# A change to a kernel

A Trainium2 kernel in raw Bass. Each change is traced through the code before it is run; then its result is given, and at the end why.

## The inputs

From the reference program:

~~~python
kernel_name = 'mk_seq_preln_d1_jaxref_r4_56402a'
_drawn_inputs = setup_inputs
def setup_inputs(seed: int=0):
    np.random.seed(seed)
    _w = jnp.asarray
    def _L0_attn_setup():
        import jax, jax.numpy as jnp
        import numpy as np
        EMBED_DIM = 512
        NUM_HEADS = 32
        HEAD_DIM = EMBED_DIM // NUM_HEADS
        BATCH = 2
        SEQ_LEN = 512
        key = jax.random.key(seed)
        ks = jax.random.split(key, 5)
        scale = 1.0 / np.sqrt(EMBED_DIM)
        x = jax.random.normal(ks[0], (BATCH, SEQ_LEN, EMBED_DIM), dtype=jnp.float32)
        Wq = jax.random.normal(ks[1], (EMBED_DIM, EMBED_DIM), dtype=jnp.float32) * scale
        Wk = jax.random.normal(ks[2], (EMBED_DIM, EMBED_DIM), dtype=jnp.float32) * scale
        Wv = jax.random.normal(ks[3], (EMBED_DIM, EMBED_DIM), dtype=jnp.float32) * scale
        Wo = jax.random.normal(ks[4], (EMBED_DIM, EMBED_DIM), dtype=jnp.float32) * scale
        return {'x': x, 'Wq': Wq, 'Wk': Wk, 'Wv': Wv, 'Wo': Wo}
    _L0_attn_in = _L0_attn_setup()
    def _L0_ffn_setup():
        import jax, jax.numpy as jnp
        import numpy as np
        HIDDEN = 512
        INTER = 1376
        LUT_SIZE = 16
        def _ghost_linear(x, idx, lut):
            w = lut[idx]
            return jnp.einsum('bsh,oh->bso', x, w)
        key = jax.random.key(seed)
        k_x, k_lut, k_g, k_u, k_d = jax.random.split(key, 5)
        x = jax.random.normal(k_x, (2, 1024, HIDDEN), dtype=jnp.float32)
        lut = jax.random.normal(k_lut, (LUT_SIZE,), dtype=jnp.float32) * 0.02
        gate_idx = jax.random.randint(k_g, (INTER, HIDDEN), 0, LUT_SIZE, dtype=jnp.int32)
        up_idx = jax.random.randint(k_u, (INTER, HIDDEN), 0, LUT_SIZE, dtype=jnp.int32)
        down_idx = jax.random.randint(k_d, (HIDDEN, INTER), 0, LUT_SIZE, dtype=jnp.int32)
        return {'x': x, 'lut': lut, 'gate_idx': gate_idx, 'up_idx': up_idx, 'down_idx': down_idx}
    _L0_ffn_in = _L0_ffn_setup()
    _d = {'L0_attn_x': _L0_attn_in['x'], 'L0_attn_Wq': _L0_attn_in['Wq'], 'L0_attn_Wk': _L0_attn_in['Wk'], 'L0_attn_Wv': _L0_attn_in['Wv'], 'L0_attn_Wo': _L0_attn_in['Wo'], 'L0_ffn_lut': _L0_ffn_in['lut'], 'L0_ffn_gate_idx': _L0_ffn_in['gate_idx'], 'L0_ffn_up_idx': _L0_ffn_in['up_idx'], 'L0_ffn_down_idx': _L0_ffn_in['down_idx']}
    _x0 = _d['L0_attn_x']
    _d['L0_attn_x'] = jax.random.normal(jax.random.fold_in(jax.random.key(seed), 1), (2, 2048, 512), dtype=_x0.dtype)
    del _x0
    return _d
def setup_inputs(seed=0):
    import zlib
    import numpy as np
    out = dict(_drawn_inputs(seed))
    spreads = {}
    factors = {}
    for name, (base, spread) in spreads.items():
        noise = np.random.default_rng([zlib.crc32(name.encode()), seed]).standard_normal(out[name].shape)
        drawn = base * np.exp(spread * noise) if base else spread * noise
        out[name] = jnp.asarray(drawn.astype(out[name].dtype))
    for name, factor in factors.items():
        out[name] = (out[name] * factor).astype(out[name].dtype)
    return out
~~~

## The kernel

This version passes the check below. Parts that the changes do not touch are left out, as marked.

~~~python
from contextlib import ExitStack
import concourse.bass as bass
from concourse import mybir
from concourse.alu_op_type import AluOpType as ALU
ACT = mybir.ActivationFunctionType
AX_X = mybir.AxisListType.X
F32 = mybir.dt.float32
F32R = mybir.dt.float32r
I16 = mybir.dt.int16
U16 = mybir.dt.uint16
I32 = mybir.dt.int32
U8 = mybir.dt.uint8
P = 128
EPS = 1e-5
KIB = 1024
def preln_attention_ghost_ffn(nc, x_in, wq_in, wk_in, wv_in, wo_in, lut_in, gate_in, up_in, down_in, out):
    B, S, D = x_in.shape
    I = gate_in.shape[0]
    LUT = lut_in.shape[0]
    K = D // P
    T = 4
    BT = T * P
    NG = B * S // BT
    GB = S // BT
    C = -(-I // P)
    HALF = LUT // 2
    HIGH_BIT = 3
    SCALE = 1.0 / float((D // 32) ** 0.5)
    def rows(c):
        return min(P, I - c * P)
    U = 3 * C
    NARROW = [slice(0, 1), slice(1, 2), slice(2, 4), slice(4, 6), slice(6, 8), slice(8, C)]
    MIRROR_ITEM = 2
    assert (D, K, C, NG, GB, LUT) == (512, 4, 11, 8, 4, 16)
    xb_dram = x_in.rearrange("b s d -> (b s) d").rearrange("(n p t) d -> n p t d", p=P, t=T)
    ob_dram = out.rearrange("b s d -> (b s) d").rearrange("(n p t) d -> n p t d", p=P, t=T)
    ctx = ExitStack()
    with ctx:
        base = 16512
        def at(name, kib, shape, dt):
            return nc.alloc_sbuf_tensor_at(name, shape, dt, offset=base + int(kib * KIB))
        def sem(name):
            return ctx.enter_context(nc.semaphore(name))
        w_at = [12 * c + (8 if c >= 4 else 0) for c in range(C)]
        w_hi = [at(f"w_hi{c}", w_at[c], [P, 3, D], F32R) for c in range(C)]
        w_lo = [at(f"w_lo{c}", w_at[c] + 6, [P, 3, D], F32R) for c in range(C)]
        x2t_hi = at("x2t_hi", 140, [P, K, BT], F32R)
        x2t_lo = at("x2t_lo", 148, [P, K, BT], F32R)
        m_hi = at("m_hi", 156, [P, K, D], F32R)
        m_lo = at("m_lo", 164, [P, K, D], F32R)
        x1 = [at("x1a", 48, [P, T, D], F32), at("x1b", 188, [P, T, D], F32)]
        h_hi = [at(f"h_hi{i}", 172 + 4 * i, [P, BT], F32R) for i in range(2)]
        h_lo = [at(f"h_lo{i}", 174 + 4 * i, [P, BT], F32R) for i in range(2)]
        h_gate = at("h_gate", 180, [P, BT], F32)
        h_full = at("h_full", 182, [P, BT], F32)
# ... lines 56 to 64 left out
        h_back = ([(at(f"h_back_hi{i}", 140 + 2 * i, [P, BT], F32R), at(f"h_back_lo{i}", 148 + 2 * i, [P, BT], F32R))
                   for i in range(4)] + [(h_hi[0], h_lo[0]), (h_hi[1], h_lo[1])]
                  + [(at("h_back_hi6", 180, [P, BT], F32R), at("h_back_lo6", 182, [P, BT], F32R))])
        xn_first = at("xn_first", 172, [P, T, D], F32)
# ... lines 69 to 87 left out
        picked = [at("picked0", 188, [P, D], F32), at("picked1", 190, [P, D], F32)]
        part = [at(f"part{i}", kib, [P, D], F32) for i, kib in enumerate((192, 194, 196, 198, 205.75))]
        high_bit = [at(f"high_bit{i}", 203 + i / 2, [P, D], U8) for i in range(2)]
        bit_mask = [at(f"bit_mask{i}", 200 + i / 2, [P, D], U8) for i in range(3)]
# ... lines 92 to 108 left out
        bank = [ctx.enter_context(nc.psum_tensor(f"bank{i}", [P, D], F32)) for i in range(8)]
        idx_dram = nc.dram_tensor("idx_scratch", (U, P, D), U8).ap()
        gate_dram = nc.dram_tensor("gate_scratch", (I, D), U16).ap()
        up_dram = nc.dram_tensor("up_scratch", (I, D), U16).ap()
        down_dram = nc.dram_tensor("down_scratch", (D, C * P), U16).ap()
        m_dram = nc.dram_tensor("m_scratch", (B, 2, P, K * D), F32).ap()
        h_dram = nc.dram_tensor("h_scratch", (C, 2, P, BT), F32).ap()
        second_dram = nc.dram_tensor("second_scratch", (P, T, D), F32).ap()
        x_planes_dram = nc.dram_tensor("x_planes_scratch", (T, 2 * P, D), U16).ap()
        x2_planes_dram = nc.dram_tensor("x2_planes_scratch", (T, 2 * P, D), U16).ap()
# ... lines 119 to 148 left out
        raw_o_loaded = [sem(f"raw_o_loaded{k}") for k in range(K)]
        raw_v_loaded = [sem(f"raw_v_loaded{k}") for k in range(K)]
        raw_hi_done = sem("raw_hi_done")
        raw_lo_done = sem("raw_lo_done")
        product_done = sem("product_done")
        product_hi = sem("product_hi")
        product_lo = sem("product_lo")
        smax_done = sem("smax_done")
        sbias_done = sem("sbias_done")
        sexp_done = sem("sexp_done")
        srec_done = sem("srec_done")
        m_stored = sem("m_stored")
        m_loaded = sem("m_loaded")
        x_loaded = [sem(f"x_loaded{i}") for i in range(2)]
        last_stored = sem("last_stored")
        x_split = sem("x_split")
        x_planes_stored = sem("x_planes_stored")
        x_planes_turned = [sem(f"x_planes_turned{i}") for i in range(2)]
        x_joined = sem("x_joined")
        x2_split = sem("x2_split")
        x2_planes_stored = [sem(f"x2_planes_stored{t}") for t in range(T)]
        x2_planes_turned = [sem(f"x2_planes_turned{t}") for t in range(T)]
        x2_joined = sem("x2_joined")
        out_stored = [sem(f"out_stored{i}") for i in range(2)]
        ln1_stats = sem("ln1_stats")
        ln1_done = sem("ln1_done")
        xt_turned = sem("xt_turned")
        xt_hi_done = sem("xt_hi_done")
        xt_lo_done = sem("xt_lo_done")
        second_loaded = sem("second_loaded")
        second_stored = sem("second_stored")
# ... lines 180 to 195 left out
        down_done = sem("down_done")
        last_down_done = sem("last_down_done")
        y_added = sem("y_added")
        GRAM, PROD, SCORE, TURN_V, MIX, FOLD = "gram", "prod", "score", "turn_v", "mix", "fold"
        groups = [(GRAM, 0), (GRAM, 1), (PROD, 0), (PROD, 1), (SCORE, 0), (SCORE, 1),
                  (TURN_V, 0), (MIX, 0), (FOLD, 0), (MIX, 1), (FOLD, 1)]
        number = {g: q for q, g in enumerate(groups)}
        LAST_ITEM = K * len(groups)
        WK, WQ, WO, WV = range(4)
        raws = [wk_in, wq_in]
        split_into = {WK: wa, WQ: wb, WO: wa}
        def raw_of(w, k):
            return raw_o[k] if w == WO else raw[(K * w + k) % 2]
        def product_bank(n):
            q = n // K
            return bank[4 * (q % 2 if q < number[(MIX, 1)] else 0) + n % K]
        def result_of(n):
            (name, b), m = groups[n // K], n % K
            if name == TURN_V:
                return [a[:, :, m * P:(m + 1) * P] for a in wb]
            pair = {GRAM: mat_x[b], SCORE: mat_x[b], PROD: mat_y[b], MIX: mat_y[b],
                    FOLD: (m_hi, m_lo) if b == 0 else mat_x[1]}[name]
            first = gram_first(m) if name == GRAM else 0
            return [a[:, m, first:] for a in pair]
        def as_result(n, tile):
            name, m = groups[n // K][0], n % K
            if name == TURN_V:
                return tile[:].rearrange("p (k d) -> p k d", k=K)
            return tile[:, gram_first(m):] if name == GRAM else tile[:]
        def gram_first(m):
            return P * min(m, K - 2)
        def is_score(n):
            return groups[n // K][0] == SCORE
        LEAVES = [1, 0, 3, 2, 5, 6, 7]
        LEAVES_AHEAD = 5
        OWN_LEAF = 4
        M_01, M_23, M_45, M_67, M_RY, M_WX = range(6)
        MERGES = 6
        def merge_count(u, which):
            return MERGES * u + which + 1
        def leaf_count(u, j):
            return len(LEAVES) * u + LEAVES.index(j) + 1
        def tile_of(u, j):
            one, five = (0, 4) if u % 2 == 0 else (4, 0)
            return picked[u % 2] if j == 0 else part[{1: one, 2: 1, 3: 2, 4: 3, 5: five, 6: one, 7: 2}[j]]
        def make_leaf(eng, u, j):
            eng.wait_ge(high_made, u + 1)
            if u and j in (1, 2, 3, 5):
                eng.wait_ge(merged, merge_count(u - 1, {1: M_45, 2: M_RY, 3: M_67, 5: M_WX}[j]))
            if u and j == 4:
                eng.wait_ge(picked_done, u)
            if j in (6, 7):
                eng.wait_ge(merged, merge_count(u, {6: M_01, 7: M_23}[j]))
            if j == 0 and u >= 2:
                eng.wait_ge(w_lo_done, u - 1)
            return tile_of(u, j)[:], high_bit[u % 2][:], lut_step[:, j:j + 1], lut[:, j:j + 1]
        timeline = []
        SETTLES = [(0, slice(0, 1)), (0, slice(1, T))] + [(g, slice(0, T)) for g in range(1, NG)]
        def settle(s):
            timeline.extend([("stats_mean", s), ("stats_var", s), ("rstd", s)])
        def normalised(n):
            timeline.extend([("norm", n), ("norm_low", n)])
        STRAIGHT = len(idx_in)
# ... lines 259 to 262 left out
        def index_steps(place):
            timeline.extend(("narrow", part_) for part_, at_ in enumerate(narrow_at) if at_ == place)
            timeline.extend(("idx_turn", u) for u, at_ in enumerate(turn_at) if at_ == place)
            timeline.extend(("idx", u) for u, at_ in enumerate(store_at) if at_ == place)
        MIRROR_AT = T * NG - 4
        AHEAD = 2
# ... lines 269 to 339 left out
        def prepare(b, kind, i):
            if kind == "T":
                timeline.extend([("turn", (b, i)), ("turn_high", (b, i)), ("turn_low", (b, i))])
            elif kind == "A":
                timeline.extend([("attend", (b, i)), ("add", (b, i))])
                if i == T - 1:
                    timeline.extend([("stats2", b), ("shift2", b), ("ln2", b)])
            elif kind == "X":
                timeline.extend([("x2", (b, i)), ("x2_high", (b, i)), ("x2_low", (b, i))])
# ... lines 349 to 370 left out
        ACT_LOOKS = (
# ... lines 372 to 378 left out
        DVE_LOOKS = (
# ... lines 380 to 387 left out
        def with_looks(counts, steps):
            for k, entry in enumerate(timeline):
                for _ in range(int(counts[k], 36) if k < len(counts) else 0):
                    next(steps)
                yield entry
            assert next(steps, None) is None
        pair_count = {item: i + 1 for i, item in enumerate(pair_order)}
        PAIRS = len(pair_order)
        second_down_count = {c: C + i + 1 for i, c in enumerate(second_down_order)}
        assert PAIRS == 2 * C and sorted(second_down_order) == list(range(C))
        ALTERNATE_FROM = pair_order.index((0, 5))
        assert all(b == 0 for b, c in pair_order[:ALTERNATE_FROM])
        def pair_bank(item):
            i = pair_count[item] - 1
            return bank[4:6] if i < ALTERNATE_FROM or (i - ALTERNATE_FROM) % 2 else bank[6:8]
        def same_before(item):
            i = pair_count[item] - 1
            if i <= ALTERNATE_FROM:
                return i if i < ALTERNATE_FROM else 0
            return i - 1 if i > ALTERNATE_FROM + 1 else ALTERNATE_FROM
        def back_slot(c):
            return c if c < 7 else c - 3
        def scale_of(g):
            return (rstd_kept[g], shift_kept[g]) if g < 2 else (rstd[g % 2], shift[g % 2])
        def times_stored(u):
            return 16 * (u // len(idx_wide) + 1)
# ... lines 414 to 428 left out
            def next(self):
                return None if self.last else Block(self.j, self.off + 1)
            def count(self, per, i):
                return per * self.n + (i + 1)
            def xt(self, t):
                return xt_second[t % 2] if self.second else xt
            def x2_bank(self, k):
                return bank[4 + k if self.first else 6 + k % 2]
        one_block = [Block(0, n) for n in range(3)]
        PREPARATION = {1: ["stats1"], 2: ["ln1", ("split", 0)], 3: [("split", 1), ("join", 0)],
                       4: [("split", 2), ("join", 1), ("attend", 0)], 5: [("split", 3), ("join", 2), ("attend", 1)],
                       6: [("join", 3), ("attend", 2)], 7: [("attend", 3), "stats2", "ln2", "split2"], 9: ["join2"]}
        def preparation(b, c):
            return [] if b.last else PREPARATION.get(c, [])
        def turned_count(b, t):
            return T * (b.n - 3) + t + 1
        def halves_of(tile):
            return tile.bitcast(U16).rearrange("p (d h) -> p h d", h=2)
        def m_count(b):
            return 32 if b.third else 32 * (b.n - 2)
        def norm_count(b, second):
            return NG + 2 if b.first else 2 * b.n + (9 if second else 8)
        def every_block(run):
            for n in range(2, NG):
                run(Block(0, n))
        blk = ctx.enter_context(nc.Block())
        @blk.sync
        def _(sp):
# ... lines 457 to 471 left out
            def load_raw(w, k):
                r = K * w + k
                if r >= 2:
                    sp.wait_ge(raw_lo_done, r - 1)
                sp.dma_start(raw[r % 2][:], raws[w][k * P:(k + 1) * P, :]).then_inc(raw_loaded[r % 2], 16)
            def load_gram(g):
                if g == 0:
                    for t in range(T):
                        sp.dma_start(xg[0][:, t, :], xb_dram[0][:, t, :]).then_inc(xg_first_loaded[t], 16)
                    return
                sp.dma_start(xg[g][:], xb_dram[g]).then_inc(xg_loaded[g], 16)
# ... lines 483 to 494 left out
                        for k in range(K):
                            sp.dma_start(raw_o[k][:], wo_in[k * P:(k + 1) * P, :]).then_inc(raw_o_loaded[k], 16)
                        sp.wait_ge(xg_normed, T * 7)
                        for k in range(K):
                            sp.dma_start(raw_v[k][:], wv_in[k * P:(k + 1) * P, :]).then_inc(raw_v_loaded[k], 16)
            sp.wait_ge(raw_lo_done, K * WV)
            sp.dma_start(x1[0][:], xb_dram[0]).then_inc(x_loaded[0], 16)
            def flat(tile):
                return tile[:].rearrange("p k d -> p (k d)").bitcast(F32)
            def load_x(b):
                sp.dma_start(x1[b.home][:], xb_dram[b.n]).then_inc(x_loaded[b.home], 16)
            def store(b):
                if b.last:
                    for t in range(T):
                        sp.wait_ge(y_added, b.count(T, t))
                        sp.dma_start(ob_dram[b.n][:, t, :], x1[b.home][:, t, :]).then_inc(last_stored, 16)
                    return
                sp.wait_ge(y_added, b.count(T, T - 1))
                sp.dma_start(ob_dram[b.n], x1[b.home][:]).then_inc(out_stored[b.home], 16)
            def reload_x(b):
                sp.wait_ge(out_stored[b.home], 16 * (b.j + (b.off - 2) // 2 if b.off % 2 == 0 else b.loads))
                load_x(b)
            def load_m(b):
                if not b.third:
                    sp.wait_ge(attn_done, T * b.n)
                    sp.wait_ge(x2_joined, T * (b.n - 3))
                for i, half in enumerate((m_hi, m_lo)):
                    sp.dma_start(flat(half), m_dram[0 if b.third else 1, i]).then_inc(m_loaded, 16)
            def turn_planes(b):
                def by_half(dram):
                    return dram.rearrange("(h p) d -> p h d", h=2)
# ... lines 526 to 538 left out
            def load_h(c):
                slot = back_slot(c)
                for i, half in enumerate(h_back[slot]):
                    sp.dma_start(half[:].bitcast(F32), h_dram[c, i]).then_inc(h_loaded[slot], 16)
# ... lines 543 to 573 left out
            sp.wait_ge(second_stored, 16)
            sp.dma_start(x1[0][:], second_dram).then_inc(second_back, 16)
            for c in range(7, C - 1):
                sp.wait_ge(down_done, second_down_count[c - 3])
                load_h(c)
            store(second)
            reload_x(Block(0, 3))
            for n in range(2, NG):
                b = Block(0, n)
                if not b.last:
                    turn_planes(b.next())
                store(b)
                if n + 2 < NG:
                    reload_x(Block(0, n + 2))
                    load_m(Block(0, n + 2))
            sp.wait_ge(out_stored[0], 16 * (NG // 2))
            sp.wait_ge(out_stored[1], 16 * (NG // 2 - 1))
            sp.wait_ge(last_stored, 16 * T)
        @blk.gpsimd
        def _(pool):
            pool.dma_start(lut[:], lut_in.rearrange("(a n) -> a n", a=1).to_broadcast([P, LUT])).then_inc(lut_loaded, 16)
            pool.memset(ident[:], 0.0).then_inc(const_made, 1)
            pool.wait_ge(const_made, 1)
            pool.affine_select(out=ident[:], in_=ident[:], compare_op=ALU.not_equal, fill=1.0, base=0,
                               pattern=[[-1, P]], channel_multiplier=1).then_inc(const_made, 1)
            pool.memset(power[:], -0.5).then_inc(power_made, 1)
            pool.wait_ge(power_made, 1)
            def narrow(part_):
                run, done = NARROW[part_], idx_narrowed[part_]
                span = slice(run.start * P, min(run.stop * P, I))
                for src, dst in ((gate_in, gate_dram), (up_in, up_dram)):
                    pool.dma_start(dst[span, :], src[span, :]).then_inc(done, 16)
                pool.dma_start(down_dram[:, span], down_in[:, span]).then_inc(done, 16)
                if run.stop == C:
                    pool.dma_start(down_dram[:, I:C * P], down_in[:, 0:C * P - I]).then_inc(done, 16)
            def store_idx(u):
                slot = u % len(idx_wide)
                pool.wait_ge(idx_turned[slot], times_stored(u))
                dst = idx_in[u][:] if u < STRAIGHT else idx_dram[u]
                pool.dma_start(dst, idx_wide[slot][:]).then_inc(idx_stored[slot], 16)
            def low(out_, whole, high):
                return pool.tensor_tensor(out_, whole, high.bitcast(F32), ALU.subtract)
            def root(n, scale, tiles=slice(0, T)):
                pool.wait_ge(var_made, n)
                pool.tensor_tensor(scale[:, tiles], var[:, tiles], power[:, tiles], ALU.pow).then_inc(rstd_made, 1)
            for stage, arg in timeline:
                if stage == "narrow":
                    narrow(arg)
                if stage == "idx":
                    store_idx(arg)
                if stage == "rstd":
                    g, tiles = SETTLES[arg]
                    root(arg + 1, scale_of(g)[0], tiles)
                if stage in ("stats1", "stats2"):
                    second = stage == "stats2"
                    root(norm_count(one_block[arg], second), rstd[second])
            def ffn(b):
                for c in range(C):
                    n = rows(c)
                    if c < C - 1:
                        pool.wait_ge(h_hi_done, b.count(C, c))
                        low(h_lo[c % 2][0:n, :], h_whole[c % 2][0:n, :], h_hi[c % 2][0:n, :]).then_inc(h_lo_done, 1)
                    for step in preparation(b, c):
                        if step in ("stats1", "stats2"):
                            second = step == "stats2"
                            root(norm_count(b.next(), second), rstd[second])
            every_block(ffn)
        @blk.scalar
        def _(act):
            def fetch_idx(u):
                act.wait_ge(idx_stored[u % len(idx_wide)], times_stored(u))
                act.dma_start(idx_in[u % 3][:], idx_dram[u]).then_inc(idx_back[u % 3], 16)
            def load_gram(g):
                if g >= 4:
                    act.wait_ge(xg_normed, T * (g - 3))
                act.dma_start(xg[g % 4][:], xb_dram[g]).then_inc(xg_loaded[g % 4], 16)
            def make_leaves(u, some):
                if u == 0:
                    act.wait_ge(step_made, 1)
                for j in some:
                    tile, high, step, entry = make_leaf(act, u, j)
                    act.activation(tile, high, ACT.Identity, bias=entry, scale=step).then_inc(leaf_made, 1)
                    yield
            def weight_high(u):
# ... lines 658 to 666 left out
                if u == 30:
                    act.wait_ge(second_stored, 16)
                act.copy(w_hi[c][:, kind, :], picked[u % 2][:]).then_inc(w_hi_done, 1)
            def look_up():
                yield from make_leaves(0, LEAVES[:LEAVES_AHEAD])
                for u in range(U):
                    yield from make_leaves(u, LEAVES[LEAVES_AHEAD:])
                    if u + 1 < U:
                        yield from make_leaves(u + 1, LEAVES[:LEAVES_AHEAD])
                    act.wait_ge(picked_done, u + 1)
                    if u + 3 < U:
                        fetch_idx(u + 3)
                        yield
                    weight_high(u)
                    yield
            def turn_first(step):
                b = one_block[0]
                if step == "x2":
                    act.wait_ge(product_done, K * (number[(MIX, 1)] + 1))
                    for k in range(K):
                        x2_high(b, k)
                elif step[0] == "ln1":
                    if step[1] == 0:
                        for u in range(U - len(idx_wide), U):
                            act.wait_ge(idx_stored[u % len(idx_wide)], times_stored(u))
                    normalise(b, 0, [step[1]])
# ... lines 693 to 707 left out
            def x_high(b, t):
                act.wait_ge(xt_turned, b.count(T, t))
                if b.first and t == 0:
                    act.wait_ge(raw_lo_done, K * WV)
                elif b.second:
                    if t >= 2:
                        act.wait_ge(attn_done, b.count(T, t - 2))
                elif b.third and t == 0:
                    act.wait_ge(down_done, second_down_count[C - 1])
                else:
                    act.wait_ge(attn_done, b.count(T, t - 1))
                act.copy(b.xt(t)[0][:].rearrange("p k s -> p (k s)"), bank[6][:]).then_inc(xt_hi_done, 1)
            def x2_high(b, k):
                act.wait_ge(x2_turned, b.count(K, k))
                if b.third and k == 0:
                    act.wait_ge(down_done, second_down_count[3])
                act.copy(b.x2t[0][:, k, :], b.x2_bank(k)[:]).then_inc(x2_hi_done, 1)
            for stage, arg in with_looks(ACT_LOOKS, look_up()):
# ... lines 726 to 773 left out
                if stage == "mirror":
                    (hi, lo), turned = mat_x[arg], bank[4 * arg:4 * arg + 3]
                    act.wait_ge(mirrored, arg + 1)
                    act.copy(hi[:, 2:K, 0:2 * P], turned[0][:].rearrange("p (k d) -> p k d", k=2))
# ... lines 778 to 797 left out
                if stage == "h_high":
# ... lines 799 to 807 left out
                    elif c == 0:
                        act.wait_ge(x2_turned, K)
                    into = h_kept[0] if b else h_hi[c % 2]
                    act.copy(into[0:n, :], h_full[0:n, :]).then_inc(h_hi_done, 1)
            def joined_high(b, t):
                act.wait_ge(x_joined, turned_count(b, t))
                act.wait_ge(attn_done, b.count(T, t - 1))
                act.copy(xt[0][:].rearrange("p k s -> p (k s)"), xn[:, t, :]).then_inc(xt_hi_done, 1)
            def joined2_high(b, k):
                act.copy(x2t_hi[:, k, :].rearrange("p (t s) -> p t s", t=T), xn[:, :, k * P:(k + 1) * P]).then_inc(x2_hi_done, 1)
            def ffn(b):
                for c in range(C):
                    n = rows(c)
                    act.wait_ge(gate_done, b.count(C, c))
                    act.wait_ge(down_done, b.count(C, c - 2 if c >= 2 else -1))
                    act.activation(h_silu[c % 2][0:n, :], bank[4][0:n, :], ACT.Silu).then_inc(silu_done, 1)
                    act.wait_ge(h_done, b.count(C, c))
                    act.copy(h_hi[c % 2][0:n, :], h_whole[c % 2][0:n, :]).then_inc(h_hi_done, 1)
                    for step in preparation(b, c):
                        if step == "ln1":
                            act.wait_ge(x2_lo_done, b.count(K, K - 1))
                            normalise(b.next(), 0)
                        elif step == "ln2":
                            act.wait_ge(xt_lo_done, b.next().count(T, T - 1))
                            normalise(b.next(), 1)
                        elif step[0] == "join":
                            joined_high(b.next(), step[1])
                if not b.last:
                    act.wait_ge(x2_joined, turned_count(b.next(), T - 1))
                    act.wait_ge(up_done, b.count(C, C - 1))
                    for k in range(K):
                        joined2_high(b.next(), k)
            every_block(ffn)
        @blk.tensor
        def _(pe):
            def products(out_, terms):
                last = None
                for i, ((lh, ll), (rh, rl)) in enumerate(terms):
                    for j, (a, b) in enumerate(((lh, rh), (ll, rh), (lh, rl))):
                        last = pe.matmul(out_, a, b, start=(i == 0 and j == 0), stop=(i == len(terms) - 1 and j == 2))
                return last
            def turn_x(b, t):
                pe.wait_ge(ln1_done, b.count(T, t))
                if b.first and t == 0:
                    pe.wait_ge(product_lo, K * (number[(MIX, 0)] + 1))
                elif b.third and t == 0:
                    pe.wait_ge(silu_done, PAIRS)
                elif t == 0:
                    pe.wait_ge(x2_lo_done, b.count(K, -1))
                else:
                    pe.wait_ge(xt_lo_done, b.count(T, t - 1))
                for k in range(K):
                    last = pe.transpose(bank[6][:, k * P:(k + 1) * P], b.xn[:, t, k * P:(k + 1) * P], ident[:])
                last.then_inc(xt_turned, 1)
            def attend(b, t):
# ... lines 863 to 871 left out
                hi, lo = b.xt(t)
                products(bank[7][:], [((hi[:, k, :], lo[:, k, :]), (m_hi[:, k, :], m_lo[:, k, :]))
                                      for k in range(K)]).then_inc(attn_done, 1)
            def turn_x2_by_tile(b):
                for t in range(T):
                    pe.wait_ge(ln2_done, b.count(T, t))
                    for k in range(K):
                        last = pe.transpose(b.x2_bank(k)[:, t * P:(t + 1) * P], b.xn[:, t, k * P:(k + 1) * P], ident[:])
                        if t == T - 1:
                            last.then_inc(x2_turned, 1)
            def turn_x2(b, k):
                if k == 0:
                    pe.wait_ge(ln2_done, b.count(T, T - 1))
                if k >= 2:
                    pe.wait_ge(x2_lo_done, b.count(K, k - 2))
                for t in range(T):
                    last = pe.transpose(b.x2_bank(k)[:, t * P:(t + 1) * P], b.xn[:, t, k * P:(k + 1) * P], ident[:])
                last.then_inc(x2_turned, 1)
            def gate_or_up(tile, c, kind, b, fresh=False):
                n = rows(c)
                for k in range(K):
                    if fresh:
                        pe.wait_ge(x2_lo_done, b.count(K, k))
                    wh, wl = (w[c][:, kind, k * P:k * P + n] for w in (w_hi, w_lo))
                    xh, xl = (x[:, k, :] for x in b.x2t)
                    for j, (a, x) in enumerate(((wh, xh), (wl, xh), (wh, xl))):
                        last = pe.matmul(tile[0:n, :], a, x, start=(k == 0 and j == 0), stop=(k == K - 1 and j == 2))
                return last
            def down_tile(t, c, h, start, stop):
                n, tokens = rows(c), slice(t * P, (t + 1) * P)
                hi, lo = (half[0:n, tokens] for half in h)
                w = w_hi[c][0:n, 2, :], w_lo[c][0:n, 2, :]
                for j, (a, x) in enumerate(((hi, w[0]), (lo, w[0]), (hi, w[1]))):
                    last = pe.matmul(bank[t][:], a, x, start=start and j == 0, stop=stop and j == 2)
                return last
            operands = {PROD: (mat_x, wa), SCORE: (wb, mat_y), MIX: (mat_x, wa), FOLD: (wb, mat_y)}
            before = {PROD: GRAM, SCORE: PROD, MIX: SCORE, FOLD: MIX}
            weight = {PROD: WK, SCORE: WQ, MIX: WO}
            pe.wait_ge(const_made, 2)
            for stage, arg in timeline:
                if stage == "gram":
                    i, batch = arg, arg // (T * GB)
                    pe.wait_ge(xg_lo_done, i + 1)
                    start, stop = i % (T * GB) == 0, i % (T * GB) == T * GB - 1
                    hi, lo = xg_hi[i % 4], xg_lo[i % 4]
                    for m in range(K):
                        rows_of, cols = slice(m * P, (m + 1) * P), slice(gram_first(m), D)
                        for j, (a, b) in enumerate(((hi, hi), (lo, hi), (hi, lo))):
                            last = pe.matmul(bank[4 * batch + m][:, cols], a[:, rows_of], b[:, cols],
                                             start=start and j == 0, stop=stop and j == 2)
                        if stop:
                            last.then_inc(product_done, 1)
                    if not stop:
                        last.then_inc(xg_used, 1)
                    elif i + 4 < T * NG:
                        pe.wait_ge(product_done, K * (batch + 1))
                        pe.sem_inc(xg_used, 1)
                if stage == "mirror":
# ... lines 930 to 932 left out
                    for i, half in enumerate(mat_x[b]):
                        source = half[:].bitcast(F32)
                        for j, (row, col) in enumerate(pairs):
                            pe.transpose(bank[4 * b + i][:, j * P:(j + 1) * P], source[:, row, col * P:(col + 1) * P], ident[:])
                        last = pe.transpose(bank[4 * b + 2][:, i * P:(i + 1) * P], source[:, 0, P:2 * P], ident[:])
                    last.then_inc(mirrored, 1)
                if stage == "product":
# ... lines 940 to 944 left out
                    if name == TURN_V:
# ... lines 946 to 948 left out
                        last.then_inc(product_done, 1)
                        continue
                    left, right = operands[name]
                    left = left[b] if name in (PROD, MIX) else left
# ... lines 953 to 978 left out
                if stage == "down":
                    b, c = arg
                    h = h_hi[c % 2], h_lo[c % 2]
                    if b == 0:
                        pe.wait_ge(h_lo_done, pair_count[arg])
# ... lines 984 to 991 left out
                        pe.wait_ge(h_loaded[slot], 32 * (2 if c >= 7 else 1))
                        h = h_back[slot]
                    start = c == (C - 1 if b else 0)
                    stop = c == (second_down_order[-1] if b else C - 1)
                    for t in range(T):
                        if b and start:
                            pe.wait_ge(y_added, t + 1)
                        last = down_tile(t, c, h, start, stop)
                    last.then_inc(down_done, 1)
            def ffn(b):
                def down(c):
                    pe.wait_ge(h_lo_done, b.count(C, c))
                    if c == 0:
                        pe.wait_ge(y_added, b.count(T, -1))
                    for t in range(T):
                        last = down_tile(t, c, (h_hi[c % 2], h_lo[c % 2]), c == 0, c == C - 1)
                        if b.last and c == C - 1:
                            last.then_inc(last_down_done, 1)
                    if not (b.last and c == C - 1):
                        last.then_inc(down_done, 1)
                for c in range(C):
                    for kind, done, read in ((0, gate_done, silu_done), (1, up_done, h_done)):
                        pe.wait_ge(read, b.count(C, c - 1))
                        gate_or_up(bank[4 + kind], c, kind, b, c == 0 and kind == 0).then_inc(done, 1)
                    for step in preparation(b, c):
                        if step[0] == "attend":
                            attend(b.next(), step[1])
                    if c:
                        down(c - 1)
                down(C - 1)
            every_block(ffn)
        @blk.vector
        def _(dve):
            def stats_of(x, t):
                dve.bn_stats(bn[:, t, :], x[:, t, :]).then_inc(bn_made, 1)
            def stats_mean(n, tiles=slice(0, T)):
                dve.wait_ge(bn_made, T * (n - 1) if tiles.stop == T else tiles.stop)
                dve.memset(unused[:], 0.0)
                for t in range(tiles.start, tiles.stop):
                    last = dve.bn_aggr(mv[:, t, :], bn[:, t, :])
                last.then_inc(mv_made, 1)
            def stats_var(n, tiles=slice(0, T)):
                dve.wait_ge(mv_made, n)
                dve.tensor_scalar(var[:, tiles], mv[:, tiles, 1], EPS, None, ALU.add).then_inc(var_made, 1)
            def stats_shift(n, scale, bias, done, tiles=slice(0, T)):
                dve.wait_ge(rstd_made, n)
                dve.scalar_tensor_tensor(out=bias[:, tiles], in0=mv[:, tiles, 0], scalar=-1.0, in1=scale[:, tiles], op0=ALU.mult,
                                         op1=ALU.mult).then_inc(done, 1)
            def merge(bit, keep, other):
                return dve.copy_predicated(keep[:], bit_mask[bit][:], other[:])
            def pairs_of(byte):
                return byte * 257
            def find_bit(u, bit):
                dve.tensor_scalar(bit_mask[bit][:].bitcast(I16), idx_in[u % 3][:].bitcast(I16), pairs_of(1 << bit),
                                  None, ALU.bitwise_and).then_inc(bits_found, 1)
            def find_high(u):
                if u < STRAIGHT:
                    dve.wait_ge(idx_stored[u], 16)
                else:
                    dve.wait_ge(idx_back[u % 3], 16 * (u // 3))
                dve.tensor_scalar(high_bit[u % 2][:].bitcast(I16), idx_in[u % 3][:].bitcast(I16), HIGH_BIT, pairs_of(1),
                                  ALU.logical_shift_right, ALU.bitwise_and).then_inc(high_made, 1)
            def low(out_, whole, high):
                return dve.tensor_tensor(out_, whole, high.bitcast(F32), ALU.subtract)
            def weight_low(u):
                c, kind = u // 3, u % 3
                dve.wait_ge(w_hi_done, u + 1)
                low(w_lo[c][:, kind, :], picked[u % 2][:], w_hi[c][:, kind, :]).then_inc(w_lo_done, 1)
            def look_up():
                find_high(0)
# ... lines 1062 to 1064 left out
                for u in range(U):
# ... lines 1066 to 1073 left out
                    tile, high, step, entry = make_leaf(dve, u, OWN_LEAF)
                    dve.tensor_scalar(tile, high, step, entry, ALU.mult, ALU.add).then_inc(own_leaf_made, 1)
                    yield
                    if u + 1 < U:
# ... lines 1078 to 1110 left out
            def x_low(b, t):
                dve.wait_ge(xt_hi_done, b.count(T, t))
                hi, lo = (a[:].rearrange("p k s -> p (k s)") for a in b.xt(t))
                dve.tensor_tensor(lo, bank[6][:], hi.bitcast(F32), ALU.subtract).then_inc(xt_lo_done, 1)
            def add_attention(b, t):
                dve.wait_ge(attn_done, b.count(T, t))
                dve.wait_ge(ln1_done, b.count(T, t))
                dve.tensor_tensor(b.x1[:, t, :], bank[7][:], b.x1[:, t, :], ALU.add).then_inc(x1_done, 1)
                if t:
                    dve.wait_ge(x1_done, b.count(T, t - 1))
                    stats_of(b.x1, t - 1)
            def x2_low(b, k):
                dve.wait_ge(x2_hi_done, b.count(K, k))
                hi, lo = b.x2t
                dve.tensor_tensor(lo[:, k, :], b.x2_bank(k)[:], hi[:, k, :].bitcast(F32), ALU.subtract).then_inc(x2_lo_done, 1)
            def add_y(b):
                if not b.last:
                    dve.wait_ge(down_done, b.count(C, C - 1))
                if b.second:
                    dve.wait_ge(second_back, 16)
                for t in range(T):
                    if b.last:
                        dve.wait_ge(last_down_done, t + 1)
                    dve.tensor_tensor(x1[b.home][:, t, :], bank[t][:], x1[b.home][:, t, :], ALU.add).then_inc(y_added, 1)
            def stats1(b):
                n = norm_count(b, False)
                dve.wait_ge(x_loaded[b.home], 16 * b.loads)
                dve.wait_ge(ln1_done, b.count(T, -1))
                for t in range(T):
                    stats_of(b.x1, t)
                stats_mean(n)
                stats_var(n)
                stats_shift(n, rstd[0], shift[0], ln1_stats)
            def stats2(b, n):
                dve.wait_ge(x1_done, b.count(T, T - 1))
                if b.first:
                    dve.wait_ge(xg_normed, T * NG)
                else:
                    dve.wait_ge(ln2_done, b.count(T, -1))
                stats_of(b.x1, T - 1)
                stats_mean(n)
                stats_var(n)
            first = one_block[0]
            for stage, arg in with_looks(DVE_LOOKS, look_up()):
# ... lines 1155 to 1189 left out
                if stage == "mirror":
                    lo, turned = mat_x[arg][1], bank[4 * arg:4 * arg + 3]
                    dve.wait_ge(mirrored, arg + 1)
                    dve.tensor_copy(lo[:, 2:K, 0:2 * P], turned[1][:].rearrange("p (k d) -> p k d", k=2)).then_inc(mirror_taken, 1)
# ... lines 1194 to 1240 left out
            def split(b, t):
                dve.wait_ge(ln1_done, b.count(T, t))
                if t:
                    dve.wait_ge(x_planes_stored, 16 * turned_count(b, t - 1))
                dve.tensor_copy(x_planes[:], halves_of(xn[:, t, :])).then_inc(x_split, 1)
            def split2(b, t):
                dve.wait_ge(ln2_done, b.count(T, t))
                dve.tensor_copy(x2_planes[t][:], halves_of(xn[:, t, :])).then_inc(x2_split, 1)
            def joined(tile, turned):
                return dve.tensor_copy(tile.bitcast(U16).rearrange("p (k s h) -> p k h s", k=K, h=2),
                                       turned[:].rearrange("p k (h s) -> p k h s", h=2))
            def join(b, t):
                dve.wait_ge(x_planes_turned[t % 2], 16 * (2 * (b.n - 3) + t // 2 + 1))
                joined(xn[:, t, :], x_turned[t % 2]).then_inc(x_joined, 1)
                dve.wait_ge(xt_hi_done, b.count(T, t))
                hi, lo = (a[:].rearrange("p k s -> p (k s)") for a in xt)
                low(lo, xn[:, t, :], hi).then_inc(xt_lo_done, 1)
            def join2(b, t):
                dve.wait_ge(x2_planes_turned[t], 16 * (b.n - 2))
                joined(xn[:, t, :], x2_turned_planes[t]).then_inc(x2_joined, 1)
            def joined2_low(b, k):
                dve.wait_ge(x2_hi_done, b.count(K, k))
                hi, lo = (a[:, k, :].rearrange("p (t s) -> p t s", t=T) for a in (x2t_hi, x2t_lo))
                low(lo, xn[:, :, k * P:(k + 1) * P], hi).then_inc(x2_lo_done, 1)
            def ffn(b):
                for c in range(C):
# ... lines 1267 to 1269 left out
                    if c == C - 1:
                        dve.wait_ge(h_lo_done, b.count(C, c - 1))
                    dve.tensor_tensor(h_whole[c % 2][0:n, :], bank[5][0:n, :], h_silu[c % 2][0:n, :], ALU.mult).then_inc(h_done, 1)
                    if c == C - 1:
                        dve.wait_ge(h_hi_done, b.count(C, c))
                        low(h_lo[c % 2][0:n, :], h_whole[c % 2][0:n, :], h_hi[c % 2][0:n, :]).then_inc(h_lo_done, 1)
                    for s in preparation(b, c):
                        if s == "stats1":
# ... lines 1278 to 1299 left out
_INS = ["L0_attn_x", "L0_attn_Wq", "L0_attn_Wk", "L0_attn_Wv", "L0_attn_Wo", "L0_ffn_lut", "L0_ffn_gate_idx",
        "L0_ffn_up_idx", "L0_ffn_down_idx"]
_ARGS = ["x_in", "wq_in", "wk_in", "wv_in", "wo_in", "lut_in", "gate_in", "up_in", "down_in"]
def kernel(**inputs):
# ... lines 1304 to 1309 left out
    for name, arg in zip(_INS, _ARGS):
        a = _np.ascontiguousarray(inputs[name])
        arrays[f"in_{name}"] = a
        args[arg] = nc.dram_tensor(f"in_{name}", a.shape, _mybir.dt.from_np(a.dtype), kind="ExternalInput").ap()
    shape = arrays["in_L0_attn_x"].shape
    out = nc.dram_tensor("out_dram", shape, _mybir.dt.float32, kind="ExternalOutput").ap()
# ... lines 1316 to 1319 left out
~~~

## The check

Each version is built for the chip and then run in the instruction-level simulator with its race detector on. The run must end, and the outputs must be finite and agree with the reference within bounds. A version can fail by a data race, a semaphore race, a deadlock, NaN or inf, wrong values, a read of memory that it has not written, or a refusal by the build. The simulator fills memory that was never written with NaN and refuses most reads of bytes that still belong to an earlier tile.

## Change 1, to the kernel above

~~~diff
--- before.py
+++ after.py
@@ -24,6 +24,7 @@
     GB = S // BT
     C = -(-I // P)
     HALF = LUT // 2
+    LEFT, RIGHT = slice(0, D // 2), slice(D // 2, D)
     HIGH_BIT = 3
     SCALE = 1.0 / float((D // 32) ** 0.5)
     def rows(c):
@@ -161,6 +162,8 @@
         m_loaded = sem("m_loaded")
         x_loaded = [sem(f"x_loaded{i}") for i in range(2)]
         last_stored = sem("last_stored")
+        right_added = sem("right_added")
+        right_stored = sem("right_stored")
         x_split = sem("x_split")
         x_planes_stored = sem("x_planes_stored")
         x_planes_turned = [sem(f"x_planes_turned{i}") for i in range(2)]
@@ -507,7 +510,8 @@
                 if b.last:
                     for t in range(T):
                         sp.wait_ge(y_added, b.count(T, t))
-                        sp.dma_start(ob_dram[b.n][:, t, :], x1[b.home][:, t, :]).then_inc(last_stored, 16)
+                        part = LEFT if t == T - 1 else slice(0, D)
+                        sp.dma_start(ob_dram[b.n][:, t, part], x1[b.home][:, t, part]).then_inc(last_stored, 16)
                     return
                 sp.wait_ge(y_added, b.count(T, T - 1))
                 sp.dma_start(ob_dram[b.n], x1[b.home][:]).then_inc(out_stored[b.home], 16)
@@ -589,6 +593,7 @@
             sp.wait_ge(out_stored[0], 16 * (NG // 2))
             sp.wait_ge(out_stored[1], 16 * (NG // 2 - 1))
             sp.wait_ge(last_stored, 16 * T)
+            sp.wait_ge(right_stored, 16)
         @blk.gpsimd
         def _(pool):
             pool.dma_start(lut[:], lut_in.rearrange("(a n) -> a n", a=1).to_broadcast([P, LUT])).then_inc(lut_loaded, 16)
@@ -838,6 +843,8 @@
                     for k in range(K):
                         joined2_high(b.next(), k)
             every_block(ffn)
+            act.wait_ge(right_added, 1)
+            act.dma_start(ob_dram[NG - 1][:, T - 1, RIGHT], Block(0, NG - 1).x1[:, T - 1, RIGHT]).then_inc(right_stored, 16)
         @blk.tensor
         def _(pe):
             def products(out_, terms):
@@ -897,12 +904,12 @@
                     for j, (a, x) in enumerate(((wh, xh), (wl, xh), (wh, xl))):
                         last = pe.matmul(tile[0:n, :], a, x, start=(k == 0 and j == 0), stop=(k == K - 1 and j == 2))
                 return last
-            def down_tile(t, c, h, start, stop):
+            def down_tile(t, c, h, start, stop, part=slice(0, D)):
                 n, tokens = rows(c), slice(t * P, (t + 1) * P)
                 hi, lo = (half[0:n, tokens] for half in h)
-                w = w_hi[c][0:n, 2, :], w_lo[c][0:n, 2, :]
+                w = w_hi[c][0:n, 2, part], w_lo[c][0:n, 2, part]
                 for j, (a, x) in enumerate(((hi, w[0]), (lo, w[0]), (hi, w[1]))):
-                    last = pe.matmul(bank[t][:], a, x, start=start and j == 0, stop=stop and j == 2)
+                    last = pe.matmul(bank[t][:, part], a, x, start=start and j == 0, stop=stop and j == 2)
                 return last
             operands = {PROD: (mat_x, wa), SCORE: (wb, mat_y), MIX: (mat_x, wa), FOLD: (wb, mat_y)}
             before = {PROD: GRAM, SCORE: PROD, MIX: SCORE, FOLD: MIX}
@@ -1004,7 +1011,12 @@
                     if c == 0:
                         pe.wait_ge(y_added, b.count(T, -1))
                     for t in range(T):
-                        last = down_tile(t, c, (h_hi[c % 2], h_lo[c % 2]), c == 0, c == C - 1)
+                        h = h_hi[c % 2], h_lo[c % 2]
+                        if b.last and c == C - 1 and t == T - 1:
+                            for part in (LEFT, RIGHT):
+                                down_tile(t, c, h, False, part == RIGHT, part).then_inc(last_down_done, 1)
+                            continue
+                        last = down_tile(t, c, h, c == 0, c == C - 1)
                         if b.last and c == C - 1:
                             last.then_inc(last_down_done, 1)
                     if not (b.last and c == C - 1):
@@ -1131,6 +1143,13 @@
                 for t in range(T):
                     if b.last:
                         dve.wait_ge(last_down_done, t + 1)
+                    if b.last and t == T - 1:
+                        dve.tensor_tensor(x1[b.home][:, t, LEFT], bank[t][:, LEFT], x1[b.home][:, t, LEFT],
+                                          ALU.add).then_inc(y_added, 1)
+                        dve.wait_ge(last_down_done, T + 1)
+                        dve.tensor_tensor(x1[b.home][:, t, RIGHT], bank[t][:, RIGHT], x1[b.home][:, t, RIGHT],
+                                          ALU.add).then_inc(right_added, 1)
+                        continue
                     dve.tensor_tensor(x1[b.home][:, t, :], bank[t][:], x1[b.home][:, t, :], ALU.add).then_inc(y_added, 1)
             def stats1(b):
                 n = norm_count(b, False)
~~~

### Trace

1. The hunks, in order.
- Constants: `LEFT` is columns 0:256 and `RIGHT` is 256:512, since D = 512.
- New semaphores `right_added` and `right_stored`.
- SP `store`, last block: tile t = 3 stores only `LEFT` of `x1[b.home]` to `ob_dram[7]`, still on `last_stored`.
- SP tail: added `sp.wait_ge(right_stored, 16)`.
- ACT tail: waits for `right_added`, then a DMA of `Block(0, NG - 1).x1[:, 3, RIGHT]` to `ob_dram[7][:, 3, RIGHT]`, incrementing `right_stored`.
- PE `down_tile`: new argument `part` slices `w_hi[c]`, `w_lo[c]` and `bank[t]`.
- PE `down`: for the last block, c = 10, t = 3, two calls (`LEFT`, then `RIGHT`) into `bank[3]`, each incrementing `last_down_done`.
- DVE `add_y`: for the last block, t = 3, two adds out of `bank[3]`, incrementing `y_added` and `right_added`.

2. Counts of `last_down_done`. It is incremented only when `b.last and c == C - 1`, that is block 7, c = 10.
- t = 0, 1, 2: `last.then_inc(last_down_done, 1)` gives 1, 2, 3.
- t = 3, `LEFT`: three matmuls, the third gives 4.
- t = 3, `RIGHT`: three matmuls, the third gives 5.

DVE waits with `dve.wait_ge(last_down_done, t + 1)` for 1, 2, 3, 4, and then `dve.wait_ge(last_down_done, T + 1)` for 5. Every value is reached. All increments sit on matmuls, which the Trainium skill ("TensorE: Matmul & The Clock Gate") states start and end in program order, so each count names one matmul. The `continue` skips the old increment for t = 3. The trailing `if not (b.last and c == C - 1)` is false here, so `last` is not reused. Nothing hangs on this semaphore.

3. Does the accumulation in `bank[3]` stay right? At c = 0, `down_tile(3, 0, h, True, False)` writes `bank[3][:]` with `start=True` on j = 0, over all 512 columns and 128 partitions (`tokens` is 128 wide). Chunks c = 1 to 9 add over all columns. At c = 10, `rows(10) = min(128, 1376 - 1280) = 96`. Both halves pass `start=False`, so no matmul clears written-bits, and the bits of all 512 columns are set. `LEFT` adds the three products into columns 0:256 with `w_hi[10][0:96, 2, 0:256]` and its low part, and `RIGHT` does likewise for 256:512. Each column receives the same 33 products as before. `stop` is true only on the sixth matmul, so the group opened at c = 0 is still open after the `LEFT` matmuls. The sums are unchanged.

4. Operand legality of the split matmuls. The stationary operand is `[96, 128]` float32r, and the moving operand is `[96, 256]` float32r, starting at element 2·512 + 0 or 2·512 + 256 of the row, 4-byte aligned. The output is `[128, 256]` fp32, at byte 0 or 1024 of one 2 KiB bank, contiguous and under 512 columns. These operands meet the one-bank and alignment limits.

5. What does PE do while DVE reads `bank[3][:, LEFT]`? `bank = [... nc.psum_tensor(f"bank{i}", [P, D], F32) ...]` makes each tensor 512 × 4 = 2048 bytes per partition, exactly one bank. `LEFT` and `RIGHT` are therefore two column ranges of one bank, over the same four quadrants.

PE issues, with no wait inside the loop `for part in (LEFT, RIGHT)`:
- matmuls 1 to 3 into `bank[3][:, 0:256]`, the third raising the count to 4;
- matmuls 4 to 6 into `bank[3][:, 256:512]`, the sixth raising it to 5.

DVE at t = 3 waits for count 4 only, then runs `dve.tensor_tensor(x1[b.home][:, t, LEFT], bank[t][:, LEFT], x1[b.home][:, t, LEFT], ALU.add)`. The wait for 5 stands after this instruction.

Is there a line that holds matmuls 4 to 6 until that read ends? PE's waits in `down` are `h_lo_done` and, for c = 0 only, `y_added`. Both come before the t loop. Is there a line that holds the read until count 5? The only wait before it is for `t + 1 = 4`. So the DVE read of `bank[3]` and three PE writes of `bank[3]` have no order in either direction.

The Trainium skill ("PSUM — Partial Sum Buffer") states that two engines on one bank and quadrant at once raise `PSUM_COLLISION` even at disjoint columns, that colliding readers get wrong data, and that guards must go by bank and quadrant rather than by address. The same page allows a read in the middle of an accumulation group only when it is synchronised, and this read is not synchronised against the later writes. The missing order is a property of the program and holds on every schedule. This is a PSUM bank conflict.

6. How did the earlier form avoid this? At t = 0, count 1 released a read of `bank[0]` while PE wrote `bank[1]`, and the same held for t = 1 and 2. At t = 3, count 4 came after the final write to `bank[3]`. The change removes that last property, and tiles 0 to 2 keep theirs.

7. The second add. It follows `dve.wait_ge(last_down_done, T + 1)`, after which PE has no instruction left, since `down(C - 1)` ends `ffn` of the last block. It touches `x1[..., 3, RIGHT]`, disjoint from the first add's output, so no same-engine read-after-write arises. This access is ordered.

8. `y_added` and the SP stores. Block 7 increments to `b.count(T, t) = 4·7 + t + 1` = 29, 30, 31, 32, with 32 now on the `LEFT` add. SP waits for 32 and reads only `x1[b.home][:, 3, LEFT]`, while the second add writes `RIGHT`: disjoint SBUF bytes. `last_stored` still gets four increments of 16, matching `16 * T` = 64.

9. The ACT store. `act.wait_ge(right_added, 1)` is met by the `RIGHT` add, and the DMA reads those columns afterwards. ACT may issue a plain DMA, with fp32 on both sides and an increment of 16, and runs of 1024 bytes per partition. Its DRAM destination is disjoint from SP's `LEFT` store. `right_stored` has one writer and one waiter at 16. Whether `Block(0, NG - 1).x1` equals `x1[b.home]` is decided in `__init__`, which is left out. The printed lines load into `x1[b.home]` in `load_x` and read `b.x1` in `stats1`, which agrees with that.

10. Weighing. Counts, sums, shapes and stores all close (steps 2 to 4 and 7 to 9). A fault remains: the `LEFT` add reads `bank[3]` at count 4 while the `RIGHT` matmuls write the same bank with nothing ordering them. It is certain on every schedule and comes before any comparison of outputs. The remaining doubt is whether the detector tracks PSUM by bank or by byte, and the check lists a bank conflict among its races. The forecast is a data race on `bank[3]` in the last block.

Verdict before the run: it fails with a data race (chance of passing: 10 in 100).

### Result

The version failed with a data race.

~~~text
PsumBankConflict: PSUM bank conflict (core 0): DVE READ(bank3) and the earlier PE WRITE(bank3) both use PSUM bank 3, partitions 0-31, and nothing orders them: the earlier instruction is PE instruction #4455 and engine DVE is only synchronized with PE instructions through #4452.
Prior Instruction I-7851 :  PE Matmult out=[dt.float32@bank3_set+256:[[512, 128], [1, 256]]] in=[dt.float32r@w_lo10_70_set+1280:[[1536, 96], [1, 256]], dt.float32r@h_hi0_77_set+384:[[512, 96], [1, 128]]] start_tensor_calc=False stop_tensor_calc=True tile_size=(128, 128) tile_position=(0, 0)  update:S[last_down_done]++1
Current Instruction I-10169 : DVE TensorTensor wait:S[last_down_done]>=4 out=[dt.float32@x1a_75_set+1536:[[2048, 128], [1, 256]]] in=[dt.float32@bank3_set:[[512, 128], [1, 256]], dt.float32@x1a_75_set+1536:[[2048, 128], [1, 256]]] op=AluOpType.add  update:S[y_added]++1
~~~

## Trying a fix

Step 5 of the trace found this fault. The message's DVE read, released by `last_down_done` >= 4, knows PE through #4452; the final `RIGHT` matmul #4455 still writes bank 3. `RIGHT` needs its own bank through all chunks. Printed code leaves bank 6 idle there.

~~~diff
--- before.py
+++ after.py
@@ -910,5 +910,5 @@
                 w = w_hi[c][0:n, 2, part], w_lo[c][0:n, 2, part]
                 for j, (a, x) in enumerate(((hi, w[0]), (lo, w[0]), (hi, w[1]))):
-                    last = pe.matmul(bank[t][:, part], a, x, start=start and j == 0, stop=stop and j == 2)
+                    last = pe.matmul(bank[6 if part == RIGHT else t][:, part], a, x, start=start and j == 0, stop=stop and j == 2)
                 return last
             operands = {PROD: (mat_x, wa), SCORE: (wb, mat_y), MIX: (mat_x, wa), FOLD: (wb, mat_y)}
@@ -1013,11 +1013,8 @@
                     for t in range(T):
                         h = h_hi[c % 2], h_lo[c % 2]
-                        if b.last and c == C - 1 and t == T - 1:
-                            for part in (LEFT, RIGHT):
-                                down_tile(t, c, h, False, part == RIGHT, part).then_inc(last_down_done, 1)
-                            continue
-                        last = down_tile(t, c, h, c == 0, c == C - 1)
-                        if b.last and c == C - 1:
-                            last.then_inc(last_down_done, 1)
+                        for part in (LEFT, RIGHT) if b.last and t == T - 1 else (slice(0, D),):
+                            last = down_tile(t, c, h, c == 0, c == C - 1, part)
+                            if b.last and c == C - 1:
+                                last.then_inc(last_down_done, 1)
                     if not (b.last and c == C - 1):
                         last.then_inc(down_done, 1)
@@ -1148,5 +1145,5 @@
                                           ALU.add).then_inc(y_added, 1)
                         dve.wait_ge(last_down_done, T + 1)
-                        dve.tensor_tensor(x1[b.home][:, t, RIGHT], bank[t][:, RIGHT], x1[b.home][:, t, RIGHT],
+                        dve.tensor_tensor(x1[b.home][:, t, RIGHT], bank[6][:, RIGHT], x1[b.home][:, t, RIGHT],
                                           ALU.add).then_inc(right_added, 1)
                         continue
~~~

Count 4 now follows the last write to bank 3, and the later matmuls touch only bank 6. Each half starts at c = 0 and stops at c = 10 in its own bank, so the 33 products per column and counts 1 to 5 stay. The new risk is an unseen use of bank 6 in the last block; its printed readers finish before block 7 begins, behind the `x2_lo_done` and `silu_done` waits. A pass is likely. Chance of passing: 92 in 100.

The patched version passed the check.

The run confirms that the bank conflict is gone and that no unordered use of bank 6 was met in the simulator; the patched version was not run on a chip. The patch cures the fault: the `LEFT` add still runs unordered with the `RIGHT` matmuls, now in another bank. It gives up bank 6 for the last block and splits tile 3 in every chunk, 66 matmuls in place of 36. That bank 6 is idle rested partly on left-out lines.

## Why change 1 failed

Two engines must be ordered by bank and quadrant, not by address, or use different banks: the Trainium skill ("PSUM — Partial Sum Buffer") reports a collision error and wrong reads even at disjoint columns, so a chip would be harmed wherever the two overlap (not run). Before the change, each count of `last_down_done` followed the final write to the bank that it released.

The trace in hindsight. Step 5 decided it, and the run bears it out. One clause is false: step 10 says that the check lists a bank conflict among its races, but the check as printed names only a data race and a semaphore race; the result shows that a bank conflict counts as a data race. The doubt in step 10, bank or byte, is settled: accesses to disjoint columns are still reported as a bank conflict. Step 9 rested on the left-out `__init__` for `Block(0, NG - 1).x1`, and step 8 took `b.n` = 7 from it; the patched version keeps the split stores and passes in the simulator.

To carry over. When a matmul output is split by columns so that another engine can read the first part early, check whether the parts share one 2 KiB PSUM bank. If they do, the reader's wait count must cover the last matmul into that bank, or, where the first part's accumulation group is no longer open, the later matmuls must wait for the read, or the parts must accumulate in different banks from their first matmul on.
